# Batched retention layer, quantised gated MLP, grouped causal attention, iterative row refinement

A Trainium2 kernel in raw Bass, and a series of changes to it. Each change is traced through the code, then its result is given.

For each batch entry the kernel runs four stages, "a" to "d", over a resident activation `X` of four 128-row tiles, and afterwards a row-wise refinement and a final pass. The sync queue loads weights into `w_raw`; ScalarE and the vector engine split each chunk into a high part `W[0]` and a low part `W[1]`, and TensorE multiplies from those into two-bank PSUM rings. In stage "a", `a_step` walks ten causal blocks per head group with a lag of three, and `accumulate` adds finished projections into `y_acc`. Between stages the `HANDOVER` steps normalise `y_acc`, add it to `X` and normalise `X`, with gpsimd computing each reciprocal deviation in `rstds`. Ordering between engines is by explicit semaphores, most of whose expected values `Signal.at` computes from per-batch and per-step increment counts.

## The inputs

The reference program's inputs, by name, type and shape:

~~~text
L0_attn_x: float32 [8, 512, 512]
L0_attn_wq: float32 [2048, 512]
L0_attn_wk: float32 [512, 512]
L0_attn_wv: float32 [512, 512]
L0_attn_wo: float32 [512, 2048]
L0_ffn_gate_w: int32 [2048, 512]
L0_ffn_gate_scale: float32 [2048]
L0_ffn_up_w: int32 [2048, 512]
L0_ffn_up_scale: float32 [2048]
L0_ffn_down_w: int32 [512, 2048]
L0_ffn_down_scale: float32 [512]
L1_attn_wq: float32 [512, 512]
L1_attn_wk: float32 [128, 512]
L1_attn_wv: float32 [128, 512]
L1_attn_wo: float32 [512, 512]
L1_ffn_in_gamma: float32 [512]
L1_ffn_in_beta: float32 [512]
L1_ffn_agg_w: float32 [512, 512]
L1_ffn_agg_b: float32 [512]
L1_ffn_pn_gamma: float32 [512]
L1_ffn_pn_beta: float32 [512]
L1_ffn_d1_w: float32 [512, 2048]
L1_ffn_d1_b: float32 [2048]
L1_ffn_d2_w: float32 [2048, 512]
L1_ffn_d2_b: float32 [512]
L1_ffn_bc_w: float32 [512, 512]
L1_ffn_bc_b: float32 [512]
L1_ffn_gate_w: float32 [512, 512]
L1_ffn_gate_b: float32 [512]
L1_ffn_out_gamma: float32 [512]
L1_ffn_out_beta: float32 [512]
~~~

## The kernel

This version passes the check below. Parts that the changes do not touch are left out, as marked.

~~~python
from contextlib import ExitStack
import concourse.bass as bass
from concourse import mybir
ALU = mybir.AluOpType
ACT = mybir.ActivationFunctionType
F32 = mybir.dt.float32
F32R = mybir.dt.float32r
BF16 = mybir.dt.bfloat16
I32 = mybir.dt.int32
AX_X = mybir.AxisListType.X
P = 128
S = 512
D = 512
KD = D // P
NT = S // P
H0, KV0, DH0 = 16, 4, 128
HG = H0 // KV0
I0 = 2048
NQ = 4
IC = I0 // NQ // P
H1, KV1, HD1 = 32, 8, 16
LN_EPS = 1e-5
ZERO_POINT = 128.0
BLOCKS = [(i, j) for i in range(NT) for j in range(i + 1)]
NBLK = len(BLOCKS)
LAG = 3
HEADS1 = [(q, n) for q in range(2) for n in range(2)]
SINGLE, DOUBLE = [[h] for h in HEADS1], [HEADS1[:2], HEADS1[2:]]
S1_BANKS = [(i, hs) for i, sets in ((0, DOUBLE), (1, DOUBLE), (2, SINGLE), (3, SINGLE)) for hs in sets]
S2_BANKS = [(j, hs) for j, sets in ((0, SINGLE), (1, SINGLE), (2, DOUBLE), (3, DOUBLE)) for hs in sets]
NS = len(S1_BANKS)
K_STEPS = 4
EPS_FFN = 1e-6
R = 32
ROW_M = 48
MASKED = -1e30
class Signal:
    def __init__(self, semaphore, stages, credit=0):
        self.sem, self.credit, self.offset, self.per = semaphore, credit, {}, {}
        at = 0
        for name, per, inner in stages:
            self.offset[name], self.per[name] = at, per
            at += per * inner
        self.total = at
    def at(self, stage, b, g, k):
        value = self.offset[stage] + k + self.credit
        if self.total:
            value = b * self.total + value
        return value if g is None else g * self.per[stage] + value
W_COLS = 6144
PIECE = (0, 4096)
CHUNK = 1024
CHUNKS = ({"a": 3, "b": 4, "c": 3, "d": 2}, {"a": 2, "b": 2, "c": 2})
SPLIT_AT = {2: 0, 4: 1, 6: 2, 7: 3}
HANDOVER = [("post", 0), ("post", 1), ("pre", 0), ("post", 2), ("pre", 1), ("post", 3), ("pre", 2), ("pre", 3)]
assert len(HANDOVER) == 2 * NT
def build(nc, x, w_a, w_b, gate_scale, up_scale, down_scale,
          w_c, rope1_tables, causal, identity_b,
          w_gate, gate_b, agg_w, d1_w, d2_w, bc_w, in_gamma, in_beta, agg_b, pn_gamma, pn_beta, d1_b, d2_b,
          bc_b, out_gamma, out_beta, row_sum,
          rope0_cos, rope0_sin, decay, identity, out):
    NB = x.shape[0]
    x3_dram = nc.dram_tensor("x3_dram", [NB, S, D], F32, kind="Internal").ap()
    gate_dram = nc.dram_tensor("gate_dram", [NB, S, D], F32, kind="Internal").ap()
    bc_dram = nc.dram_tensor("bc_dram", [NB, D], F32, kind="Internal").ap()
    NL = 7 * NT
    with ExitStack() as ctx:
        def sb(name, shape, dt=F32, c=ctx):
            return c.enter_context(nc.sbuf_tensor(name, shape, dt))
        def sem(name):
            return ctx.enter_context(nc.semaphore(name))
        def signal(name, stages, credit=0):
            return Signal(sem(name), stages, credit)
        X = sb("X", [P, NT, D])
# ... lines 75 to 77 left out
        W = [sb(f"w_{n}", [P, W_COLS], F32R) for n in ("hi", "lo")]
# ... lines 79 to 83 left out
        def ring(name):
            return [ctx.enter_context(nc.psum_tensor(f"{name}{n}", [P, 512], F32)) for n in range(2)]
        proj_ps, score_ps, o_ps, y_ps = ring("proj_ps"), ring("score_ps"), ring("o_ps"), ring("y_ps")
        PROJ_A = 4 + HG
# ... lines 88 to 113 left out
        A = ExitStack()
# ... lines 115 to 126 left out
        NU = 1 + HG
# ... lines 128 to 139 left out
        B = ExitStack()
# ... lines 141 to 150 left out
        C = ExitStack()
# ... lines 152 to 157 left out
        QT = sb("QT", [P, H1 // 2, S], F32R, C)
        KT = sb("KT", [P, KV1, S], F32R, C)
# ... lines 160 to 167 left out
        NR, NQC = H1 * HD1, KV1 * HD1
# ... lines 169 to 193 left out
        def by_block(cols):
            return cols.rearrange("p (t d) -> p t d", t=NT)
        X_, G_, Z_ = ((X[:, :, :], by_block(d1w[:, 0, :])),
# ... lines 197 to 214 left out
        def wk(t, c):
            return t[:, c * P:(c + 1) * P]
        def wv(t, c):
            return t[:, (KD + c) * P:(KD + c + 1) * P]
        def wq(t, c, h):
            at = 2 * KD * P + c * HG * P + h * P
            return t[:, at:at + P]
        def wo(t, h):
            return t[:, PIECE[1] + h * D:PIECE[1] + (h + 1) * D]
        def wup(t, c, m):
            return t[:, c * 512 + m * P:c * 512 + (m + 1) * P]
        def wgate(t, c, m):
            return wup(t, KD + c, m)
        def chunk(t, n, c):
            return t[:, PIECE[n] + c * CHUNK:PIECE[n] + (c + 1) * CHUNK]
        def wkv1(t, c):
            return t[:, c * 2 * NQC:(c + 1) * 2 * NQC]
        def wq1(t, c):
            return t[:, KD * 2 * NQC + c * NR:KD * 2 * NQC + (c + 1) * NR]
        ROW_INS = 16 * 17
        W_A, W_B = (3072, 5120), (4096, 6144)
        S2_END = [sum(jj <= j for jj, _ in S2_BANKS) for j in range(NT)]
        LAST = [max(n for n, (i, j) in enumerate(BLOCKS) if i == q) for q in range(NT)]
        WO_AFTER = {LAST[1] + 2: [0], LAST[2] + 2: [1], LAST[3]: [2, 3]}
        WO_AFTER_BLOCK = {t: m + 1 for m, ts in WO_AFTER.items() for t in ts}
        @block.sync
        def _(sp):
# ... lines 242 to 244 left out
            with sp.Fori(0, NB) as b:
                def load(n, stage, g, src, ends, dt=F32):
                    start, lo, hi = PIECE[n], (0, ends[0])[n], ends[n]
                    step = src if g is None else src[bass.ds(g, 1), :, :]
                    sp.wait_ge(w_lo[n].sem, w_lo[n].at(stage, b, g, 0))
                    sp.dma_start(w_raw[:, start:start + hi - lo].bitcast(dt),
                                 step[:, :, lo:hi].rearrange("a p n -> (a p) n"))\
                        .then_inc(w_in[n].sem, 16)
                load(0, "a", 0, w_a, W_A)
                sp.wait_ge(x3_stored.sem, x3_stored.at("x", b, None, 0))
                sp.wait_ge(ln_out.sem, ln_out.at("ln", b, None, 0))
                sp.dma_start(X[:, :, :], x[bass.ds(b, 1), :, :].rearrange("a (t p) d -> p (a t) d", p=P))\
                    .then_inc(x_in.sem, 16)
# ... lines 258 to 260 left out
                def load_decay(g):
                    sp.wait_ge(p_f.sem, p_f.at("a", b, g, 0))
                    sp.dma_start(dec[:, :, :, :].rearrange("p h t i -> p (h t i)"),
                                 decay[bass.ds(g, 1), :, :].rearrange("a p n -> (a p) n"))\
                        .then_inc(decay_in.sem, 16)
# ... lines 266 to 271 left out
                load(0, "b", 0, w_b, W_B, I32)
                sp.wait_ge(resid.sem, resid.at("a", b, None, NT))
                sp.dma_start(gsc[:, :], gate_scale).then_inc(scales_in.sem, 16)
                sp.dma_start(usc[:, :], up_scale).then_inc(scales_in.sem, 16)
# ... lines 276 to 281 left out
                load(1, "c", None, w_c, W_A)
                sp.wait_ge(resid.sem, resid.at("b", b, None, NT))
                sp.dma_start(rope1[:, :, :, :].rearrange("p a t d -> p (a t d)"), rope1_tables).then_inc(consts1_in.sem, 16)
                sp.dma_start(mask[:, :], causal).then_inc(consts1_in.sem, 16)
# ... lines 286 to 289 left out
                for g in range(KV1):
                    sp.wait_ge(maxT_done.sem, maxT_done.at("c", b, None, g + 1))
                    for q in range(2):
                        sp.dma_start(QT[64 * q + ROW_M:64 * q + ROW_M + 1, 2 * g:2 * g + 2, :].bitcast(F32),
                                     maxT[2 * q:2 * q + 2, g % 2, :].bitcast(F32)).then_inc(m_in.sem, 16)
                sp.wait_ge(resid.sem, resid.at("c", b, None, NT))
                sp.dma_start(x3_dram[bass.ds(b, 1), :, :].rearrange("a (t p) d -> p (a t) d", p=P), X[:, :, :])\
                    .then_inc(x3_stored.sem, 16)
# ... lines 298 to 311 left out
            sp.dma_start(bet[:, :], out_beta.partition_broadcast(P)).then_inc(d_in, 16)
            sp.wait_ge(row.sem, row.at("post", 0, None, 2))
            sp.dma_start(bc_dram, rows[0:NB, :]).then_inc(s_bc_out, 16)
            sp.wait_ge(s_bc_out, 16)
# ... lines 316 to 328 left out
        def move_pack(copy, t, u):
            src = score_ps[u % 2][:, :].rearrange("p (n i) -> p n i", i=P)
            dst = QT[:, 4 * u:4 * u + 4, t * P:(t + 1) * P] if u < 4 else KT[:, 4 * (u - 4):4 * (u - 3), t * P:(t + 1) * P]
            return copy(dst, src)
        @block.gpsimd
        def _(pool):
            pool.memset(eps[:, :], LN_EPS).then_inc(s_pool_const, 1)
            pool.memset(minus_half[:, :], -0.5).then_inc(s_pool_const, 1)
            pool.wait_ge(s_pool_const, 2)
            pool.sem_inc(sin_done.sem, 1)
            def rstds(b, n):
                pool.wait_ge(ln_moments.sem, ln_moments.at("ln", b, None, n + 1))
                pool.tensor_tensor(var_eps[:, n:n + 1], moments[:, n, 1:2], eps[:, :], ALU.add)\
                    .then_inc(ln_var.sem, 1)
                pool.wait_ge(ln_var.sem, ln_var.at("ln", b, None, n + 1))
                pool.tensor_tensor(rstd[:, n:n + 1], var_eps[:, n:n + 1], minus_half[:, :], ALU.pow)\
                    .then_inc(ln_rstd.sem, 1)
            with pool.Fori(0, NB) as b:
                for t in range(NT):
                    rstds(b, t)
                pool.wait_ge(gate_stored.sem, gate_stored.at("x", b, None, 0))
                pool.sem_inc(s_carry, 1)
                pool.memset(y_acc[:, :, :], 0.0).then_inc(cleared.sem, 1)
                def a_step(g, last):
                    pool.wait_ge(tables_in.sem, tables_in.at("a", b, None, 32))
                    for u in range(NU):
                        pool.wait_ge(rope_sum.sem, rope_sum.at("a", b, g, max(u - 1, 0)))
                        pool.wait_ge(swap_done.sem, swap_done.at("a", b, g, 2 * u + 2))
                        pool.tensor_tensor(sines[:, u % 2, :], swapped[:, u % 2, :], sinT[:, :], ALU.mult)\
                            .then_inc(sin_done.sem, 1)
                    for n in range(NBLK):
                        pool.wait_ge(p_hi.sem, p_hi.at("a", b, g, n + 1))
                        pool.tensor_tensor(pT[1][:, n % 4, :], pf[:, n % 2, :], pT[0][:, n % 4, :].bitcast(F32),
                                           ALU.subtract).then_inc(p_lo.sem, 1)
                        if last and n == WO_AFTER_BLOCK[0] + LAG:
                            rstds(b, NT)
                with pool.Fori(0, KV0 - 1) as g:
                    a_step(g, False)
                a_step(KV0 - 1, True)
                for n in range(1, 2 * NT):
                    rstds(b, NT + n)
                pool.wait_ge(resid.sem, resid.at("a", b, None, NT))
                pool.sem_inc(s_carry, 1)
                pool.memset(y_acc[:, :, :], 0.0).then_inc(cleared.sem, 1)
                with pool.Fori(0, NQ) as g:
                    for m in range(IC):
                        pool.wait_ge(h_hi.sem, h_hi.at("b", b, g, m + 1))
                        pool.tensor_tensor(hT[1][:, m, :], hf[:, m % 2, :], hT[0][:, m, :].bitcast(F32),
                                           ALU.subtract).then_inc(h_lo.sem, 1)
                for t in range(2 * NT):
                    rstds(b, 3 * NT + t)
                pool.wait_ge(resid.sem, resid.at("b", b, None, 1))
                pool.sem_inc(s_carry, 1)
                pool.memset(q_pack[:, :, ROW_M:64].bitcast(F32), 0.0).then_inc(pads.sem, 1)
                pool.memset(k_pack[:, :, :, ROW_M:ROW_M + 1].bitcast(F32), -1.0).then_inc(pads.sem, 1)
                pool.memset(k_pack[:, :, :, ROW_M + 1:64].bitcast(F32), 0.0).then_inc(pads.sem, 1)
                pool.memset(V1[:, :, :, HD1:HD1 + 1], 1.0).then_inc(pads.sem, 1)
                pool.memset(V1[:, :, :, HD1 + 1:32], 0.0).then_inc(pads.sem, 1)
                for g in range(KV1):
                    for j in range(NT):
                        pool.wait_ge(proj_free.sem, proj_free.at("s2", b, None, g * NS + S2_END[j]))
                        pool.sem_inc(s_carry, 1)
                        pool.affine_select(out=probs[j][:, :, 0:P], in_=probs[j][:, :, 0:P], compare_op=ALU.is_ge,
                                           fill=0.0, base=0, pattern=[[0, 4], [1, P]], channel_multiplier=-1)\
                            .then_inc(masked.sem, 1)
                for t in range(2 * NT):
                    rstds(b, 5 * NT + t)
            def row_rstds(stage, g, k, eps_):
                pool.wait_ge(row.sem, row.at(stage, 0, g, 3 * k + 2))
                pool.tensor_tensor(var_eps[0:R, 0:1], moments[0:R, 0, 1:2], eps_[0:R, :], ALU.add).then_inc(row_var.sem, 1)
                pool.wait_ge(row_var.sem, row_var.at(stage, 0, g, k + 1))
                pool.tensor_tensor(rstd[0:R, 0:1], var_eps[0:R, 0:1], minus_half[0:R, :], ALU.pow).then_inc(row_rstd.sem, 1)
            pool.wait_ge(gate_stored.sem, 16 * (NB + 1))
            pool.memset(eps_ffn[:, :], EPS_FFN).then_inc(s_eps2, 1)
            pool.memset(rows[:, :], 0.0).then_inc(s_rows_clear, 1)
            pool.wait_ge(s_eps2, 1)
            row_rstds("pre", None, 0, eps)
            row_rstds("pre", None, 1, eps_ffn)
            with pool.Fori(0, K_STEPS) as g:
                row_rstds("step", g, 0, eps_ffn)
            with pool.Fori(0, NB // 2) as pair:
                for s_ in range(2):
                    b = pair * 2 + s_
                    for k, (at, eps_) in enumerate(((1, eps), (5, eps_ffn), (9, eps))):
                        for t in range(NT):
                            n = k * NT + t
                            pool.wait_ge(fin_step.sem, fin_step.at("o", b, None, at * NT + t + 1))
                            pool.tensor_tensor(var_eps[:, n:n + 1], moments[:, n, 1:2], eps_[:, :], ALU.add)\
                                .then_inc(fin_var.sem, 1)
                            pool.wait_ge(fin_var.sem, fin_var.at("o", b, None, n + 1))
# ... lines 419 to 425 left out
                    for t in range(NT):
                        pool.wait_ge(fin_step.sem, fin_step.at("o", b, None, 10 * NT + t + 1))
                        z = Z_[s_][:, t, :]
                        pool.tensor_tensor(z, z, X_[s_][:, t, :], ALU.add).then_inc(fin_out.sem, 1)
        @block.scalar
        def _(act):
            def copy(out_, in_):
                return act.activation(out_, in_, ACT.Copy)
            def front(stage, b):
                for t in range(NT):
                    act.wait_ge(proj.sem, proj.at("front_" + stage, b, None, t + 1))
                    copy(XnT[0][:, :, t * P:(t + 1) * P],
                         proj_ps[t % 2][:, :].rearrange("p (k i) -> p k i", k=KD)).then_inc(front_hi.sem, 1)
# ... lines 439 to 443 left out
            with act.Fori(0, NB) as b:
                def split(n, stage, g, c):
                    if c == 0:
                        act.wait_ge(w_in[n].sem, w_in[n].at(stage, b, g, 16))
                    src, bias = (chunk(w_raw, n, c).bitcast(I32), -ZERO_POINT) if stage == "b" else (chunk(w_raw, n, c), 0.0)
                    act.activation(chunk(W[0], n, c), src, ACT.Copy, bias=bias).then_inc(w_hi[n].sem, 1)
                for c in range(CHUNKS[0]["a"]):
                    split(0, "a", 0, c)
                front("a", b)
                def a_step(g, following):
                    def swap(u):
                        act.wait_ge(sin_done.sem, sin_done.at("a", b, g, max(u - 1, 0)))
                        act.wait_ge(proj.sem, proj.at("a", b, g, u + 1))
                        half = P // 2
                        ps = proj_ps[u % 2]
                        copy(swapped[0:half, u % 2, :], ps[half:P, :]).then_inc(swap_done.sem, 1)
                        copy(swapped[half:P, u % 2, :], ps[0:half, :]).then_inc(swap_done.sem, 1)
                    def rope_high(u):
                        act.wait_ge(rope_sum.sem, rope_sum.at("a", b, g, u + 1))
                        dst = kT[0][:, :] if u == 0 else qT[0][:, u - 1, :]
                        copy(dst, roped[:, u % 3, :]).then_inc(rope_hi.sem, 1)
                    act.wait_ge(y.sem, y.at("a", b, g, 0))
                    for c in range(CHUNKS[1]["a"]):
                        split(1, "a", g, c)
                    swap(0)
                    for u in range(1, NU):
                        swap(u)
                        rope_high(u - 1)
                    rope_high(NU - 1)
                    for n in range(NBLK + LAG):
                        if n < NBLK:
                            act.wait_ge(pv_done.sem, pv_done.at("a", b, g, n - 3))
                            act.wait_ge(p_f.sem, p_f.at("a", b, g, n + 1))
                            copy(pT[0][:, n % 4, :], pf[:, n % 2, :]).then_inc(p_hi.sem, 1)
                            if n < 2:
                                act.wait_ge(proj.sem, proj.at("a", b, g, NU + 2 + n))
                                copy(v[0][:, 2 * n:2 * n + 2, :],
                                     proj_ps[n][:, 0:2 * P].rearrange("p (t e) -> p t e", t=2)).then_inc(v_hi.sem, 1)
                        if n - LAG in LAST:
                            i = LAST.index(n - LAG)
                            act.wait_ge(pv_done.sem, pv_done.at("a", b, g, n - LAG + 1))
                            copy(oT[0][:, :, i * P:(i + 1) * P], o_ps[i % 2][:, :].rearrange("p (h i) -> p h i", h=HG))\
                                .then_inc(o_hi.sem, 1)
                        if SPLIT_AT.get(n, 4) < CHUNKS[0][following[0]]:
                            split(0, *following, SPLIT_AT[n])
# ... lines 489 to 491 left out
                front("b", b)
                def b_step(g, following):
                    act.wait_ge(scales_in.sem, scales_in.at("b", b, None, 48))
                    act.wait_ge(y.sem, y.at("b", b, g, 0))
# ... lines 496 to 513 left out
                def moves(t):
                    for u in (0, 2, 4):
                        act.wait_ge(score.sem, score.at("pack", b, None, 6 * t + u + 1))
                        move_pack(copy, t, u).then_inc(moved[0].sem, 1)
# ... lines 518 to 549 left out
                for t in range(NT):
                    act.wait_ge(y_free.sem, y_free.at("d", b, None, t + 1))
                    act.activation(y_acc[:, t, :], y_acc[:, t, :], ACT.Sigmoid).then_inc(gate_done.sem, 1)
                act.wait_ge(gate_done.sem, gate_done.at("d", b, None, NT))
                act.dma_start(gate_dram[bass.ds(b, 1), :, :].rearrange("a (t p) d -> p (a t) d", p=P), y_acc[:, :, :])\
# ... lines 555 to 566 left out
        def _(dve):
# ... lines 568 to 576 left out
            def measure(b, n, src):
                dve.bn_stats(stats[:, n, :], src).then_inc(ln_stats.sem, 1)
                dve.wait_ge(ln_stats.sem, ln_stats.at("ln", b, None, n + 1))
                dve.sem_inc(s_carry, 1)
                dve.bn_aggr(moments[:, n, :], stats[:, n, :]).then_inc(ln_moments.sem, 1)
            def norm(b, n, dst, src):
                dve.wait_ge(ln_rstd.sem, ln_rstd.at("ln", b, None, n + 1))
                dve.tensor_scalar(dst, src, moments[:, n, 0:1], rstd[:, n:n + 1], ALU.subtract, ALU.mult)\
                    .then_inc(ln_out.sem, 1)
            def low(dst, full, high):
                return dve.tensor_tensor(dst, full, high.bitcast(F32), ALU.subtract)
            def front_low(stage, b, t):
                dve.wait_ge(front_hi.sem, front_hi.at(stage, b, None, t + 1))
                low(XnT[1][:, :, t * P:(t + 1) * P], proj_ps[t % 2][:, :].rearrange("p (k i) -> p k i", k=KD),
                    XnT[0][:, :, t * P:(t + 1) * P]).then_inc(proj_free.sem, 1)
            def handover(stage, following, base, b, k):
                if k < 2 * NT:
                    which, t = HANDOVER[k]
                    if which == "pre":
                        dve.wait_ge(resid.sem, resid.at(stage, b, None, t + 1))
                    measure(b, base + k, y_acc[:, t, :] if which == "post" else X[:, t, :])
                if k >= 1:
                    which, t = HANDOVER[k - 1]
                    n = base + k - 1
                    if which == "post":
                        norm(b, n, y_acc[:, t, :], y_acc[:, t, :])
                        dve.wait_ge(ln_out.sem, ln_out.at("ln", b, None, n + 1))
                        dve.tensor_tensor(X[:, t, :], X[:, t, :], y_acc[:, t, :], ALU.add).then_inc(resid.sem, 1)
                    else:
                        if t >= 2:
                            front_low(following, b, t - 2)
                        norm(b, n, xn[:, t % 2, :], X[:, t, :])
            HANDOVER_AT = {0: (0,), 1: (1,), 2: (2, 3), 3: (4, 5, 6, 7, 8)}
            def split(n, stage, b, g, c):
                dve.wait_ge(w_hi[n].sem, w_hi[n].at(stage, b, g, c + 1))
                if stage == "b":
                    last = dve.scalar_tensor_tensor(chunk(W[1], n, c), chunk(w_raw, n, c).bitcast(I32), -ZERO_POINT,
                                                    chunk(W[0], n, c).bitcast(F32), ALU.add, ALU.subtract)
                else:
                    last = low(chunk(W[1], n, c), chunk(w_raw, n, c), chunk(W[0], n, c))
                last.then_inc(w_lo[n].sem, 1)
            with dve.Fori(0, NB) as b:
                for c in range(CHUNKS[0]["a"]):
                    split(0, "a", b, 0, c)
                dve.wait_ge(x_in.sem, x_in.at("x", b, None, 16))
                for t in range(NT):
                    measure(b, t, X[:, t, :])
                for t in range(NT):
                    if t >= 2:
                        front_low("a", b, t - 2)
                    norm(b, t, xn[:, t % 2, :], X[:, t, :])
                for t in (NT - 2, NT - 1):
                    front_low("a", b, t)
                def a_step(g, following):
                    dve.wait_ge(tables_in.sem, tables_in.at("a", b, None, 32))
                    def cosine(u):
                        dve.wait_ge(rope_lo.sem, rope_lo.at("a", b, g, max(u - 2, 0)))
                        dve.wait_ge(swap_done.sem, swap_done.at("a", b, g, 2 * u + 2))
                        dve.tensor_tensor(roped[:, u % 3, :], proj_ps[u % 2][:, :], cosT[:, :], ALU.mult)\
                            .then_inc(proj_free.sem, 1)
                    def rotate(u):
                        dve.wait_ge(proj_free.sem, proj_free.at("a", b, g, u + 1))
                        dve.wait_ge(sin_done.sem, sin_done.at("a", b, g, u + 1))
                        dve.tensor_tensor(roped[:, u % 3, :], roped[:, u % 3, :], sines[:, u % 2, :], ALU.add)\
                            .then_inc(rope_sum.sem, 1)
                    def rope_low(u):
                        dve.wait_ge(rope_hi.sem, rope_hi.at("a", b, g, u + 1))
                        dst, high = (kT[1][:, :], kT[0][:, :]) if u == 0 else (qT[1][:, u - 1, :], qT[0][:, u - 1, :])
                        low(dst, roped[:, u % 3, :], high).then_inc(rope_lo.sem, 1)
                    for c in range(CHUNKS[1]["a"]):
                        split(1, "a", b, g, c)
                    cosine(0)
                    for u in range(1, NU):
# ... lines 650 to 654 left out
                    rope_low(NU - 2)
                    rope_low(NU - 1)
                    dve.wait_ge(proj.sem, proj.at("a", b, g, NU + 1))
                    dve.tensor_copy(vT[:, :], proj_ps[NU % 2][:, :]).then_inc(proj_free.sem, 1)
                    dve.wait_ge(decay_in.sem, decay_in.at("a", b, g, 16))
                    def accumulate(t):
                        dve.wait_ge(y.sem, y.at("a", b, g, t + 1))
                        dve.tensor_tensor(y_acc[:, t, :], y_ps[t % 2][:, :], y_acc[:, t, :], ALU.add)\
                            .then_inc(y_free.sem, 1)
                        if following[0] == "b":
                            dve.wait_ge(y_free.sem, y_free.at("a", b, g, t + 1))
                            for k in HANDOVER_AT[t]:
                                handover("a", "b", NT, b, k)
                    dve.wait_ge(cleared.sem, cleared.at("a", b, None, 1))
                    dve.wait_ge(y_free.sem, y_free.at("a", b, g, 0))
                    for n in range(NBLK + LAG):
                        if n < NBLK:
                            i, j = BLOCKS[n]
                            dve.wait_ge(p_lo.sem, p_lo.at("a", b, g, n - 1))
                            dve.wait_ge(score.sem, score.at("a", b, g, n + 1))
                            dve.tensor_tensor(pf[:, n % 2, :].rearrange("p (h i) -> p h i", h=HG),
                                              score_ps[n % 2][:, :].rearrange("p (h i) -> p h i", h=HG),
                                              dec[:, :, i - j, :], ALU.mult).then_inc(p_f.sem, 1)
                            if 1 <= n <= 2:
                                dve.wait_ge(v_hi.sem, v_hi.at("a", b, g, n))
                                low(v[1][:, 2 * n - 2:2 * n, :],
                                    proj_ps[n - 1][:, 0:2 * P].rearrange("p (t e) -> p t e", t=2),
                                    v[0][:, 2 * n - 2:2 * n, :]).then_inc(proj_free.sem, 1)
                        if n - LAG in LAST:
                            i = LAST.index(n - LAG)
                            dve.wait_ge(o_hi.sem, o_hi.at("a", b, g, i + 1))
                            low(oT[1][:, :, i * P:(i + 1) * P], o_ps[i % 2][:, :].rearrange("p (h i) -> p h i", h=HG),
                                oT[0][:, :, i * P:(i + 1) * P]).then_inc(o_free.sem, 1)
                        if SPLIT_AT.get(n, 4) < CHUNKS[0][following[0]]:
                            split(0, following[0], b, following[1], SPLIT_AT[n])
                        for t in WO_AFTER.get(n - LAG - 1, []):
                            accumulate(t)
                    for t in WO_AFTER[NBLK - 1]:
                        accumulate(t)
                with dve.Fori(0, KV0 - 1) as g:
                    a_step(g, ("a", g + 1))
                a_step(KV0 - 1, ("b", 0))
                for t in (NT - 2, NT - 1):
                    front_low("b", b, t)
                def b_step(g, following):
                    dve.wait_ge(scales_in.sem, scales_in.at("b", b, None, 48))
                    dve.wait_ge(cleared.sem, cleared.at("b", b, None, 1))
                    for m in range(IC):
                        dve.wait_ge(h_lo.sem, h_lo.at("b", b, g, m - 1))
                        dve.wait_ge(score.sem, score.at("b", b, g, m + 1))
                        dve.wait_ge(proj_free.sem, proj_free.at("b", b, g, m + 1))
                        dve.scalar_tensor_tensor(hf[:, m % 2, :], score_ps[m % 2][:, :], usc[:, bass.ds(g * IC + m, 1)],
                                                 silu[:, m % 2, :], ALU.mult, ALU.mult).then_inc(h_f.sem, 1)
                        if m < CHUNKS[1]["b"]:
                            split(1, "b", b, g, m)
                    dve.wait_ge(y_free.sem, y_free.at("b", b, g, 0))
                    for t in range(NT):
# ... lines 712 to 717 left out
                        if following[0] == "c":
                            dve.wait_ge(y_free.sem, y_free.at("b", b, g, t + 1))
                            dve.tensor_tensor(y_acc[:, t, :], y_acc[:, t, :], dsc[:, :], ALU.mult).then_inc(y_scaled.sem, 1)
                            dve.wait_ge(y_scaled.sem, y_scaled.at("b", b, None, t + 1))
                            for k in HANDOVER_AT[t]:
# ... lines 723 to 730 left out
                def moves(t):
                    for u in (1, 3, 5):
                        dve.wait_ge(score.sem, score.at("pack", b, None, 6 * t + u + 1))
                        move_pack(dve.tensor_copy, t, u).then_inc(moved[1].sem, 1)
                def rotate_pairs(t, part, ps, lo_, nh):
# ... lines 736 to 755 left out
                    else:
                        dve.wait_ge(proj_free.sem, proj_free.at("qkv", b, None, 2 * t + 1))
                    dve.tensor_tensor(a_, a_, b_, ALU.add).then_inc(rot_sum.sem, 1)
                for t in range(NT):
                    rotate_pairs(t, 0, proj_ps[0], 0, H1)
# ... lines 761 to 802 left out
                for t in range(NT):
                    dve.wait_ge(y.sem, y.at("c", b, None, t + 1))
                    dve.tensor_copy(y_acc[:, t, :], y_ps[t % 2][:, :]).then_inc(y_free.sem, 1)
                    dve.wait_ge(y_free.sem, y_free.at("c", b, None, t + 1))
                    for k in HANDOVER_AT[t]:
# ... lines 808 to 810 left out
                for t in range(NT):
                    dve.wait_ge(y.sem, y.at("d", b, None, t + 1))
                    dve.tensor_tensor(y_acc[:, t, :], y_ps[t % 2][:, :], gate_bias[:, :], ALU.add).then_inc(y_free.sem, 1)
            def row_norm(stage, g, k, m, dst, src):
                dve.bn_stats(stats[0:R, 0, :], src).then_inc(row.sem, 1)
                dve.wait_ge(row.sem, row.at(stage, 0, g, k + 1))
                dve.sem_inc(s_carry, 1)
                dve.bn_aggr(moments[0:R, 0, :], stats[0:R, 0, :]).then_inc(row.sem, 1)
                dve.wait_ge(row_rstd.sem, row_rstd.at(stage, 0, g, m + 1))
                dve.tensor_scalar(dst, src, moments[0:R, 0, 0:1], rstd[0:R, 0:1], ALU.subtract, ALU.mult).then_inc(row.sem, 1)
                dve.wait_ge(row.sem, row.at(stage, 0, g, k + 3))
            def row_affine(stage, g, k, n):
                dve.tensor_tensor(rows[:, :], rows[:, :], row_consts[:, n, :], ALU.mult).then_inc(row.sem, 1)
                dve.wait_ge(row.sem, row.at(stage, 0, g, k + 1))
                dve.tensor_tensor(rows[:, :], rows[:, :], row_consts[:, n + 1, :], ALU.add).then_inc(row.sem, 1)
            def rows_T(stage, g, mm):
                dve.wait_ge(row_mm.sem, row_mm.at(stage, 0, g, mm))
                dve.tensor_copy(rowsT[:, :, :].rearrange("p c r -> p (c r)"), o_ps[0][:, 0:KD * R]).then_inc(row.sem, 1)
# ... lines 829 to 832 left out
            rows_T("pre", None, 1)
            dve.wait_ge(row_mm.sem, row_mm.at("pre", 0, None, 2))
            dve.tensor_tensor(thought[:, :], o_ps[1][0:R, :], row_consts[:, 2, :], ALU.add).then_inc(row.sem, 1)
            with dve.Fori(0, K_STEPS) as g:
                dve.wait_ge(row.sem, row.at("step", 0, g, 0))
# ... lines 838 to 840 left out
                dve.wait_ge(row_mm.sem, row_mm.at("step", 0, g, 2))
                dve.tensor_tensor(hidden, score_ps[0][:, :], bias1[:, :], ALU.add).then_inc(row.sem, 1)
                dve.wait_ge(row_mm.sem, row_mm.at("step", 0, g, 3))
                dve.tensor_copy(hiddenT[:, :, :].rearrange("p c r -> p (c r)"), score_ps[1][:, :]).then_inc(row.sem, 1)
                dve.wait_ge(row_mm.sem, row_mm.at("step", 0, g, 4))
                dve.tensor_copy(partial, proj_ps[0][:, :]).then_inc(row.sem, 1)
                dve.wait_ge(row_mm.sem, row_mm.at("step", 0, g, 5))
                dve.tensor_tensor(rows[:, :], proj_ps[1][0:R, :], row_consts[:, 5, :], ALU.add).then_inc(row.sem, 1)
                dve.wait_ge(row.sem, row.at("step", 0, g, 10))
                dve.tensor_tensor(thought[:, :], thought[:, :], rows[:, :], ALU.add).then_inc(row.sem, 1)
            rows_T("post", None, 1)
            dve.wait_ge(row_mm.sem, row_mm.at("post", 0, None, 2))
            dve.tensor_tensor(rows[:, :], o_ps[1][0:R, :], row_consts[:, 6, :], ALU.add).then_inc(row.sem, 1)
            dve.wait_ge(d_in, 32)
            with dve.Fori(0, NB // 2) as pair:
                for s_ in range(2):
                    b = pair * 2 + s_
                    X_b, G_b, Z_b = X_[s_], G_[s_], Z_[s_]
                    def done(k, t):
                        dve.wait_ge(fin_step.sem, fin_step.at("o", b, None, k * NT + t + 1))
# ... lines 861 to 871 left out
                    def fin_norm(m, src):
                        for t in range(NT):
                            n = m * NT + t
                            dve.wait_ge(fin_rstd.sem, fin_rstd.at("o", b, None, n + 1))
                            dve.tensor_scalar(Z_b[:, t, :], src[:, t, :], moments[:, n, 0:1], rstd[:, n:n + 1],
                                              ALU.subtract, ALU.mult).then_inc(fin_step.sem, 1)
                    fin_measure(0, 0, X_b, True)
                    fin_norm(0, X_b)
                    for t in range(NT):
                        dve.wait_ge(fin_gate.sem, fin_gate.at("o", b, None, t + 1))
                        done(2, t)
                        dve.tensor_tensor(Z_b[:, t, :], Z_b[:, t, :], G_b[:, t, :], ALU.add).then_inc(fin_step.sem, 1)
                    fin_measure(4, 1, Z_b, False)
                    for t in range(NT):
# ... lines 886 to 889 left out
                    for t in range(NT):
                        n = NT + t
                        done(6, t)
                        dve.scalar_tensor_tensor(Z_b[:, t, :], Z_b[:, t, :], rstd[:, n:n + 1], bet[:, :],
                                                 ALU.mult, ALU.add).then_inc(fin_step.sem, 1)
                    fin_measure(8, 2, Z_b, False)
                    fin_norm(2, Z_b)
        @block.tensor
        def _(pe):
# ... lines 899 to 911 left out
            def front(stage, b):
                for t in range(NT):
# ... lines 914 to 916 left out
                    else:
                        n = t if stage == "a" else {"b": NT, "c": 3 * NT, "d": 5 * NT}[stage] + HANDOVER.index(("pre", t))
                        pe.wait_ge(ln_out.sem, ln_out.at("ln", b, None, n + 1))
                    src = y_acc[:, t, :] if stage == "y" else xn[:, t % 2, :]
                    for c in range(KD):
# ... lines 922 to 924 left out
            with pe.Fori(0, NB) as b:
                front("a", b)
                with pe.Fori(0, KV0) as g:
                    pe.wait_ge(proj_free.sem, proj_free.at("a", b, g, 0))
                    pe.wait_ge(w_lo[0].sem, w_lo[0].at("a", b, g, CHUNKS[0]["a"]))
                    def project(use, w):
                        pe.wait_ge(proj_free.sem, proj_free.at("a", b, g, use - 1))
                        product(proj_ps[use % 2][:, :],
                                [([w(W[s_], c) for s_ in range(2)], [XnT[m_][:, c, :] for m_ in range(2)])
                                 for c in range(KD)]).then_inc(proj.sem, 1)
# ... lines 935 to 939 left out
                    for n in range(NBLK + LAG):
# ... lines 941 to 964 left out
                        for t in WO_AFTER.get(m, []):
                            if t == 0:
                                pe.wait_ge(w_lo[1].sem, w_lo[1].at("a", b, g, CHUNKS[1]["a"]))
                            pe.wait_ge(o_free.sem, o_free.at("a", b, g, t + 1))
                            pe.wait_ge(y_free.sem, y_free.at("a", b, g, t - 1))
# ... lines 970 to 973 left out
                with pe.Fori(0, NQ) as g:
                    pe.wait_ge(proj_free.sem, proj_free.at("b", b, g, 0))
                    pe.wait_ge(w_lo[0].sem, w_lo[0].at("b", b, g, CHUNKS[0]["b"]))
                    for m in range(IC):
                        for w, ps, free, done in ((wup, score_ps, h_f, score), (wgate, proj_ps, proj_free, proj)):
                            pe.wait_ge(free.sem, free.at("b", b, g, m - 1))
                            product(ps[m % 2][:, :],
                                    [([w(W[s_], c, m) for s_ in range(2)], [XnT[m_][:, c, :] for m_ in range(2)])
                                     for c in range(KD)]).then_inc(done.sem, 1)
                    pe.wait_ge(w_lo[1].sem, w_lo[1].at("b", b, g, CHUNKS[1]["b"]))
                    def hidden_ready(m):
                        pe.wait_ge(h_lo.sem, h_lo.at("b", b, g, m + 1))
# ... lines 986 to 992 left out
                pe.wait_ge(proj_free.sem, proj_free.at("front_c", b, None, NT))
                pe.wait_ge(w_lo[0].sem, w_lo[0].at("c", b, None, CHUNKS[0]["c"]))
                def packs(t):
                    pe.wait_ge(rot_lo.sem, rot_lo.at("c", b, None, 2 * t + 2))
# ... lines 997 to 1081 left out
                pe.wait_ge(proj_free.sem, proj_free.at("front_y", b, None, NT))
                pe.wait_ge(w_lo[1].sem, w_lo[1].at("c", b, None, CHUNKS[1]["c"]))
                for t in range(NT):
                    pe.wait_ge(y_free.sem, y_free.at("c", b, None, t - 1))
# ... lines 1086 to 1089 left out
                pe.wait_ge(proj_free.sem, proj_free.at("front_d", b, None, NT))
                pe.wait_ge(w_lo[0].sem, w_lo[0].at("d", b, None, CHUNKS[0]["d"]))
                for t in range(NT):
                    pe.wait_ge(y_free.sem, y_free.at("d", b, None, t - 1))
# ... lines 1094 to 1096 left out
            def rows_T(stage, g, src, k):
                pe.wait_ge(row.sem, row.at(stage, 0, g, k))
                for c in range(KD):
                    last = pe.matmul(o_ps[0][:, c * R:(c + 1) * R], src[:, c * P:(c + 1) * P], ident[0:R, 0:R],
                                     start=True, stop=True)
                last.then_inc(row_mm.sem, 1)
                pe.wait_ge(row.sem, row.at(stage, 0, g, k + 1))
            def linear(w):
                for c in range(KD):
                    last = pe.matmul(o_ps[1][0:R, :], rowsT[:, c, :], w[:, c, :], start=(c == 0), stop=(c == KD - 1))
                last.then_inc(row_mm.sem, 1)
# ... lines 1108 to 1130 left out
def rope0_tables():
    import numpy as np
    inv = np.float32(1) / np.float32(10000) ** (np.arange(0, DH0, 2, dtype=np.float32) / np.float32(DH0))
    ang = (np.arange(S, dtype=np.float32)[:, None] * inv[None, :].astype(np.float32)).T
    cos, sin = np.cos(ang), np.sin(ang)
    return (np.concatenate([cos, cos]).astype(np.float32), np.concatenate([-sin, sin]).astype(np.float32))
# ... lines 1137 to 1145 left out
def decay_table():
    import numpy as np
    lam = np.exp2(np.float32(-8) * np.arange(1, H0 + 1, dtype=np.float32) / np.float32(H0)).astype(np.float32)
    diff = (np.arange(NT)[:, None] * P + np.arange(P)[None, :])[None] - np.arange(P)[:, None, None]
    diff = diff.astype(np.float32)
    t = np.where(diff[None] >= 0, np.exp(-lam[:, None, None, None] * np.maximum(diff[None], 0)), 0)
    t = t.reshape(KV0, HG, P, NT, P).transpose(0, 2, 1, 3, 4)
    return np.ascontiguousarray(t.reshape(KV0, P, HG * NT * P).astype(np.float32))
def kernel(**inputs):
# ... lines 1155 to 1159 left out
    def rows(w, n, per):
        return w.reshape(n, per, KD, P).transpose(0, 3, 2, 1).reshape(n, P, KD * per)
    def cols(w, n):
        k = w.shape[1] // n // P
        return w.T.reshape(n, k, P, w.shape[0]).transpose(0, 2, 1, 3).reshape(n, P, k * w.shape[0])
    def blocks(w):
        return w.reshape(-1, P, w.shape[1]).transpose(1, 0, 2)
    cos0, sin0 = rope0_tables()
    arrays = {
# ... lines 1169 to 1187 left out
        "row_sum": np.tile(np.eye(R, dtype=np.float32), (P // R, 1)),
# ... lines 1189 to 1193 left out
    args = {k: nc.dram_tensor(k, v.shape, mybir.dt.from_np(v.dtype), kind="ExternalInput").ap()
            for k, v in arrays.items()}
    out = nc.dram_tensor("out", arrays["x"].shape, F32, kind="ExternalOutput").ap()
# ... lines 1197 to 1200 left out
~~~

## The check

Each version is built for the chip and then run in the instruction-level simulator with its race detector on. The run must end, and the outputs must be finite and agree with the reference within bounds. A version can fail by a data race (a PSUM bank conflict among them), a semaphore race, a deadlock, NaN or inf, wrong values, a read of memory that it has not written, or a refusal by the build. The simulator fills memory that was never written with NaN and refuses most reads of bytes that still belong to an earlier tile.

## Change 1, to the kernel above

This one passes the check and is taken as given; a later change starts from it.

~~~diff
--- before.py
+++ after.py
@@ -343,6 +343,13 @@
                 pool.wait_ge(ln_var.sem, ln_var.at("ln", b, None, n + 1))
                 pool.tensor_tensor(rstd[:, n:n + 1], var_eps[:, n:n + 1], minus_half[:, :], ALU.pow)\
                     .then_inc(ln_rstd.sem, 1)
+            def handover(b, base, k):
+                if k < 2 * NT:
+                    rstds(b, base + k)
+                if k >= 1 and HANDOVER[k - 1][0] == "post":
+                    t = HANDOVER[k - 1][1]
+                    pool.wait_ge(ln_out.sem, ln_out.at("ln", b, None, base + k))
+                    pool.tensor_tensor(X[:, t, :], X[:, t, :], y_acc[:, t, :], ALU.add).then_inc(resid.sem, 1)
             with pool.Fori(0, NB) as b:
                 for t in range(NT):
                     rstds(b, t)
~~~

## Change 2, on top of change 1

~~~diff
--- before.py
+++ after.py
@@ -52,7 +52,7 @@
 CHUNK = 1024
 CHUNKS = ({"a": 3, "b": 4, "c": 3, "d": 2}, {"a": 2, "b": 2, "c": 2})
 SPLIT_AT = {2: 0, 4: 1, 6: 2, 7: 3}
-HANDOVER = [("post", 0), ("post", 1), ("pre", 0), ("post", 2), ("pre", 1), ("post", 3), ("pre", 2), ("pre", 3)]
+HANDOVER = [("post", 0), ("post", 1), ("post", 2), ("pre", 0), ("post", 3), ("pre", 1), ("pre", 2), ("pre", 3)]
 assert len(HANDOVER) == 2 * NT
 def build(nc, x, w_a, w_b, gate_scale, up_scale, down_scale,
           w_c, rope1_tables, causal, identity_b,
@@ -368,12 +368,12 @@
                         pool.tensor_tensor(pT[1][:, n % 4, :], pf[:, n % 2, :], pT[0][:, n % 4, :].bitcast(F32),
                                            ALU.subtract).then_inc(p_lo.sem, 1)
                         if last and n == WO_AFTER_BLOCK[0] + LAG:
-                            rstds(b, NT)
+                            handover(b, NT, 0)
                 with pool.Fori(0, KV0 - 1) as g:
                     a_step(g, False)
                 a_step(KV0 - 1, True)
-                for n in range(1, 2 * NT):
-                    rstds(b, NT + n)
+                for k in range(1, 2 * NT):
+                    handover(b, NT, k)
                 pool.wait_ge(resid.sem, resid.at("a", b, None, NT))
                 pool.sem_inc(s_carry, 1)
                 pool.memset(y_acc[:, :, :], 0.0).then_inc(cleared.sem, 1)
@@ -382,8 +382,8 @@
                         pool.wait_ge(h_hi.sem, h_hi.at("b", b, g, m + 1))
                         pool.tensor_tensor(hT[1][:, m, :], hf[:, m % 2, :], hT[0][:, m, :].bitcast(F32),
                                            ALU.subtract).then_inc(h_lo.sem, 1)
-                for t in range(2 * NT):
-                    rstds(b, 3 * NT + t)
+                for k in range(2 * NT):
+                    handover(b, 3 * NT, k)
                 pool.wait_ge(resid.sem, resid.at("b", b, None, 1))
                 pool.sem_inc(s_carry, 1)
                 pool.memset(q_pack[:, :, ROW_M:64].bitcast(F32), 0.0).then_inc(pads.sem, 1)
@@ -398,8 +398,8 @@
                         pool.affine_select(out=probs[j][:, :, 0:P], in_=probs[j][:, :, 0:P], compare_op=ALU.is_ge,
                                            fill=0.0, base=0, pattern=[[0, 4], [1, P]], channel_multiplier=-1)\
                             .then_inc(masked.sem, 1)
-                for t in range(2 * NT):
-                    rstds(b, 5 * NT + t)
+                for k in range(2 * NT):
+                    handover(b, 5 * NT, k)
             def row_rstds(stage, g, k, eps_):
                 pool.wait_ge(row.sem, row.at(stage, 0, g, 3 * k + 2))
                 pool.tensor_tensor(var_eps[0:R, 0:1], moments[0:R, 0, 1:2], eps_[0:R, :], ALU.add).then_inc(row_var.sem, 1)
@@ -607,8 +607,6 @@
                     n = base + k - 1
                     if which == "post":
                         norm(b, n, y_acc[:, t, :], y_acc[:, t, :])
-                        dve.wait_ge(ln_out.sem, ln_out.at("ln", b, None, n + 1))
-                        dve.tensor_tensor(X[:, t, :], X[:, t, :], y_acc[:, t, :], ALU.add).then_inc(resid.sem, 1)
                     else:
                         if t >= 2:
                             front_low(following, b, t - 2)
@@ -623,8 +621,6 @@
                     last = low(chunk(W[1], n, c), chunk(w_raw, n, c), chunk(W[0], n, c))
                 last.then_inc(w_lo[n].sem, 1)
             with dve.Fori(0, NB) as b:
-                for c in range(CHUNKS[0]["a"]):
-                    split(0, "a", b, 0, c)
                 dve.wait_ge(x_in.sem, x_in.at("x", b, None, 16))
                 for t in range(NT):
                     measure(b, t, X[:, t, :])
@@ -632,6 +628,8 @@
                     if t >= 2:
                         front_low("a", b, t - 2)
                     norm(b, t, xn[:, t % 2, :], X[:, t, :])
+                    if 1 <= t <= CHUNKS[0]["a"]:
+                        split(0, "a", b, 0, t - 1)
                 for t in (NT - 2, NT - 1):
                     front_low("a", b, t)
                 def a_step(g, following):
@@ -674,7 +672,7 @@
                                 handover("a", "b", NT, b, k)
                     dve.wait_ge(cleared.sem, cleared.at("a", b, None, 1))
                     dve.wait_ge(y_free.sem, y_free.at("a", b, g, 0))
-                    for n in range(NBLK + LAG):
+                    for n in range(NBLK + LAG + 1):
                         if n < NBLK:
                             i, j = BLOCKS[n]
                             dve.wait_ge(p_lo.sem, p_lo.at("a", b, g, n - 1))
@@ -687,15 +685,16 @@
                                 low(v[1][:, 2 * n - 2:2 * n, :],
                                     proj_ps[n - 1][:, 0:2 * P].rearrange("p (t e) -> p t e", t=2),
                                     v[0][:, 2 * n - 2:2 * n, :]).then_inc(proj_free.sem, 1)
-                        if n - LAG in LAST:
-                            i = LAST.index(n - LAG)
+                        if n - LAG - 1 in LAST:
+                            i = LAST.index(n - LAG - 1)
                             dve.wait_ge(o_hi.sem, o_hi.at("a", b, g, i + 1))
                             low(oT[1][:, :, i * P:(i + 1) * P], o_ps[i % 2][:, :].rearrange("p (h i) -> p h i", h=HG),
                                 oT[0][:, :, i * P:(i + 1) * P]).then_inc(o_free.sem, 1)
-                        if SPLIT_AT.get(n, 4) < CHUNKS[0][following[0]]:
-                            split(0, following[0], b, following[1], SPLIT_AT[n])
-                        for t in WO_AFTER.get(n - LAG - 1, []):
-                            accumulate(t)
+                        if SPLIT_AT.get(n - 1, 4) < CHUNKS[0][following[0]]:
+                            split(0, following[0], b, following[1], SPLIT_AT[n - 1])
+                        if n < NBLK + LAG:
+                            for t in WO_AFTER.get(n - LAG - 1, []):
+                                accumulate(t)
                     for t in WO_AFTER[NBLK - 1]:
                         accumulate(t)
                 with dve.Fori(0, KV0 - 1) as g:
~~~

The change moves the residual add into `X` from the vector engine to gpsimd, reorders `HANDOVER`, moves the first splits into the normalisation loop, and runs the `oT` low parts and later splits one iteration later. Two things are to be checked: whether each `resid` wait in `measure`'s caller is met without a cycle through `rstds`, and whether the lengthened loop does each low part, split and `accumulate` once.

Gpsimd's `handover` call `k` first runs `rstds(b, base + k)`, which needs the vector engine's `measure` of step `k`, and then adds the tile of step `k - 1`, which needs that step's `norm`, issued in vector call `k`. So a "pre" step needs its tile's "post" step at least two places earlier. "post" 0 to 3 stand at 0, 1, 2, 4 and "pre" 0 to 3 at 3, 5, 6, 7. The adds come from gpsimd calls 1, 2, 3 and 5, each below the step that awaits it, and no circle forms. Each add reads `y_acc` behind its `ln_out` wait, and the vector engine reads the new `X` behind its `resid` wait.

`n` now runs 0 to 13 and `LAST` is `[0, 2, 5, 9]`. The low parts fall at `n` = 4, 6, 9, 13, once each. The splits fall at 3, 5, 7 and, for stage "b", 8. `accumulate` takes tile 0 at `n` = 8 and tile 1 at 11, after the low parts at 4 and 6 that TensorE's `o_free` waits need; `if n < NBLK + LAG:` excludes 13, so tiles 2 and 3 run only in the loop after, behind the last low part. The three first splits run once, at `t` = 1 to 3, needing only `w_hi`, which ScalarE raises before `front("a", b)`.

Verdict: it passes the check.

Result: the version passed the check.

## Change 3, on top of change 2

~~~diff
--- before.py
+++ after.py
@@ -52,7 +52,7 @@
 CHUNK = 1024
 CHUNKS = ({"a": 3, "b": 4, "c": 3, "d": 2}, {"a": 2, "b": 2, "c": 2})
 SPLIT_AT = {2: 0, 4: 1, 6: 2, 7: 3}
-HANDOVER = [("post", 0), ("post", 1), ("post", 2), ("pre", 0), ("post", 3), ("pre", 1), ("pre", 2), ("pre", 3)]
+HANDOVER = [("post", 0), ("post", 1), ("pre", 0), ("post", 2), ("pre", 1), ("post", 3), ("pre", 2), ("pre", 3)]
 assert len(HANDOVER) == 2 * NT
 def build(nc, x, w_a, w_b, gate_scale, up_scale, down_scale,
           w_c, rope1_tables, causal, identity_b,
~~~

The change puts `HANDOVER` back in its earlier order, with `("pre", 0)` and `("pre", 1)` one place sooner, while gpsimd keeps the residual add. Two things are to be checked: whether the `resid` increment that each "pre" step awaits comes from a gpsimd `handover` call that does not itself need that step's `ln_moments`, and whether each "post" tile's `accumulate` precedes its steps under `HANDOVER_AT`.

The "pre" steps now stand at 2, 4, 6, 7 and the "post" steps at 0, 1, 3, 5. Gpsimd adds a "post" tile of step `m` in its call `m + 1`, after `rstds(b, base + m + 1)` and after `ln_out` reports that tile's `norm`. The adds therefore come from calls 1, 2, 4 and 6, and the "pre" steps that await them are 2, 4, 6 and 7. The tightest cases are 1 before 2 and 6 before 7. Gpsimd's call 6 needs the vector engine's `measure` of step 6 and `norm` of step 5, both issued in vector call 6, ahead of call 7's `resid` wait. No call needs `ln_moments` of the step that waits on it.

`HANDOVER_AT` gives tile 0 step 0, tile 1 step 1, tile 2 steps 2 and 3, tile 3 steps 4 to 8. "post" 2 at step 3 and "post" 3 at step 5 each follow their own `accumulate`, behind the wait on `y_free.at("a", b, g, t + 1)`. TensorE's `HANDOVER.index(("pre", t))` follows the same list, so its `ln_out` counts move with the order.

Verdict: it passes the check.

Result: the version passed the check.

## Change 4, to the kernel above

~~~diff
--- before.py
+++ after.py
@@ -667,7 +667,7 @@
                                 handover("a", "b", NT, b, k)
                     dve.wait_ge(cleared.sem, cleared.at("a", b, None, 1))
                     dve.wait_ge(y_free.sem, y_free.at("a", b, g, 0))
-                    for n in range(NBLK + LAG):
+                    for n in range(NBLK + LAG + 1):
                         if n < NBLK:
                             i, j = BLOCKS[n]
                             dve.wait_ge(p_lo.sem, p_lo.at("a", b, g, n - 1))
~~~

The change lengthens the vector engine's block loop in `a_step` by one iteration, to `range(NBLK + LAG + 1)`, and leaves its body and the loop after it alone. Two things are to be checked: whether each tile `t` in `WO_AFTER` still reaches `accumulate` exactly once per `g`, and whether `y_free` and `ln_moments` still receive the increments that their `Signal` offsets count.

`NBLK` is 10 and `LAG` is 3, so `n` now runs 0 to 13. `LAST` is `[0, 2, 5, 9]` and `WO_AFTER` is `{4: [0], 7: [1], 9: [2, 3]}`. `WO_AFTER.get(n - LAG - 1, [])` gives tile 0 at `n` = 8, tile 1 at 11 and, in the new iteration 13, tiles 2 and 3. `for t in WO_AFTER[NBLK - 1]:` then calls both again, so the order is 0, 1, 2, 3, 2, 3.

The second `accumulate(2)` waits for `y.at("a", b, g, 3)`, which the first already passed. It reads `y_acc[:, 2, :]`, written two vector instructions earlier, and with `following[0]` equal to "a" no `y_free` wait lies between. That read is unordered against the write, and on a chip `y_ps[0]` would also be added twice.

The counts break as well, but later: `y_free` rises by 6 per `g` where four tiles are counted, and in the batch's last `a_step` `k` = 2 to 7 are measured twice, giving `ln_moments` six increments too many.

Verdict: it fails with a data race.

Result: the version failed with a data race.

~~~text
RaceCondition: Single-core race (core 0)
READ(y_acc) without proper synchronization with prior op WRITE(y_acc) which is DVE instruction #59, but this READ is only synchronized with DVE instructions through #58.
Prior Instruction I-3013 : DVE TensorTensor wait:S[s_y]>=R[DVE_tmp_3010] out=[dt.float32@y_acc_set+1024:[[2048, 128], [1, 512]]] in=[dt.float32@y_ps0_set:[[512, 128], [1, 512]], dt.float32@y_acc_set+1024:[[2048, 128], [1, 512]]] op=AluOpType.add  update:S[s_y_free]++1
Current Instruction I-3019 : DVE TensorTensor wait:S[s_y]>=R[DVE_tmp_3010] out=[dt.float32@y_acc_set+1024:[[2048, 128], [1, 512]]] in=[dt.float32@y_ps0_set:[[512, 128], [1, 512]], dt.float32@y_acc_set+1024:[[2048, 128], [1, 512]]] op=AluOpType.add  update:S[s_y_free]++1
~~~

## Change 5, on top of change 2

~~~diff
--- before.py
+++ after.py
@@ -685,16 +685,15 @@
                                 low(v[1][:, 2 * n - 2:2 * n, :],
                                     proj_ps[n - 1][:, 0:2 * P].rearrange("p (t e) -> p t e", t=2),
                                     v[0][:, 2 * n - 2:2 * n, :]).then_inc(proj_free.sem, 1)
-                        if n - LAG - 1 in LAST:
-                            i = LAST.index(n - LAG - 1)
+                        if n - LAG in LAST:
+                            i = LAST.index(n - LAG)
                             dve.wait_ge(o_hi.sem, o_hi.at("a", b, g, i + 1))
                             low(oT[1][:, :, i * P:(i + 1) * P], o_ps[i % 2][:, :].rearrange("p (h i) -> p h i", h=HG),
                                 oT[0][:, :, i * P:(i + 1) * P]).then_inc(o_free.sem, 1)
-                        if SPLIT_AT.get(n - 1, 4) < CHUNKS[0][following[0]]:
-                            split(0, following[0], b, following[1], SPLIT_AT[n - 1])
-                        if n < NBLK + LAG:
-                            for t in WO_AFTER.get(n - LAG - 1, []):
-                                accumulate(t)
+                        if SPLIT_AT.get(n, 4) < CHUNKS[0][following[0]]:
+                            split(0, following[0], b, following[1], SPLIT_AT[n])
+                        for t in WO_AFTER.get(n - LAG - 1, []):
+                            accumulate(t)
                     for t in WO_AFTER[NBLK - 1]:
                         accumulate(t)
                 with dve.Fori(0, KV0 - 1) as g:
~~~

The change returns the `oT` low parts and the weight splits to their earlier iterations and drops the `n < NBLK + LAG` test around `accumulate`, while the loop keeps its `NBLK + LAG + 1` iterations. Two things are to be checked: whether each `o_hi` and `w_hi` wait is met at the earlier iteration without a cycle, and whether `accumulate` runs exactly once per tile for each `g`.

The low parts return to `n` = 3, 5, 8, 12 and the splits to 2, 4, 6 and, for stage "b", 7. ScalarE raises `o_hi` and `w_hi` in its iterations of the same numbers, after taking `p_f` for block `n` where `n < NBLK`, and the vector engine issues that `p_f` at the top of iteration `n`, before either wait. No circle arises there, and iteration 13 adds neither a low part nor a split.

`WO_AFTER` is `{4: [0], 7: [1], 9: [2, 3]}`. With `range(NBLK + LAG + 1)` kept, `n` reaches 13, where `n - LAG - 1` is 9. Without the `n < NBLK + LAG` test that iteration runs `accumulate(2)` and `accumulate(3)`, and `for t in WO_AFTER[NBLK - 1]:` runs both again.

The repeated `accumulate(2)` has only the wait `y.at("a", b, g, 3)`, already met. In the steps followed by "a" the vector engine does not wait on `y_free` between the first one's write and the repeat, so the read of `y_acc[:, 2, :]` is unordered against it. The doubled sum and six `y_free` increments for four tiles are further faults, met after this read.

Verdict: it fails with a data race.

Result: the version failed with a data race.

~~~text
RaceCondition: Single-core race (core 0)
READ(y_acc) without proper synchronization with prior op WRITE(y_acc) which is DVE instruction #59, but this READ is only synchronized with DVE instructions through #58.
Prior Instruction I-3037 : DVE TensorTensor wait:S[s_y]>=R[DVE_tmp_3034] out=[dt.float32@y_acc_set+1024:[[2048, 128], [1, 512]]] in=[dt.float32@y_ps0_set:[[512, 128], [1, 512]], dt.float32@y_acc_set+1024:[[2048, 128], [1, 512]]] op=AluOpType.add  update:S[s_y_free]++1
Current Instruction I-3043 : DVE TensorTensor wait:S[s_y]>=R[DVE_tmp_3034] out=[dt.float32@y_acc_set+1024:[[2048, 128], [1, 512]]] in=[dt.float32@y_ps0_set:[[512, 128], [1, 512]], dt.float32@y_acc_set+1024:[[2048, 128], [1, 512]]] op=AluOpType.add  update:S[s_y_free]++1
~~~
